# A change to a kernel

A Trainium2 kernel in raw Bass. Each change is traced through the code before it is run; then its result is given, and at the end why.

## The inputs

From the reference program:

~~~python
kernel_name = 'mk_audio_tower_d1_tok_audfeat2048_r4_40c506'
~~~

The reference program's inputs, by name, type and shape:

~~~text
x: float32 [64, 4096, 1]
L0_tok_W: float32 [512, 128]
L0_tok_b: float32 [512]
L0_attn_Wq: float32 [3, 512, 512]
L0_attn_Wk: float32 [3, 512, 512]
L0_attn_Wv: float32 [3, 512, 512]
L0_attn_fc_w: float32 [512, 512]
L0_attn_fc_b: float32 [512]
L0_ffn_gate_w: float32 [512, 8]
L0_ffn_w1: float32 [8, 512, 448]
L0_ffn_w2: float32 [8, 448, 512]
L0_ffn_w3: float32 [8, 512, 448]
L0_ffn_sw1: float32 [512, 448]
L0_ffn_sw2: float32 [448, 512]
L0_ffn_sw3: float32 [512, 448]
L0_ffn_expert_bias: float32 [8]
~~~

## The kernel

This version passes the check below. Parts that the changes do not touch are left out, as marked.

~~~python
import concourse.bass as bass
from concourse import mybir
from contextlib import ExitStack
BATCH, SAMPLES = 64, 4096
PATCH, STRIDE = 128, 64
SEQ = (SAMPLES - PATCH) // STRIDE + 1
PAD_SEQ = 64
DIM, HEADS, HID, EXPERTS, TOPK = 512, 3, 448, 8, 2
P, LOG_P = 128, 7
TOKENS = BATCH * PAD_SEQ
TILES = TOKENS // P
KT = DIM // P
HB = HID // KT
SLOT_TILES = (TOKENS * TOPK + EXPERTS * (P - 1)) // P
# ... lines 15 to 23 stand in the diff
        def sb(name, shape, dt=f32):
            return ctx.enter_context(nc.sbuf_tensor(name, shape, dt))
# ... lines 26 to 110 stand in the diff
        z, prob, choice, iota_e, eq, oh1, oh2, M, incl, pos = (te() for _ in range(10))
        tmp = te()
# ... lines 113 to 117 left out
        totals, ntiles, ends, starts = (words(EXPERTS) for _ in range(4))
# ... lines 119 to 130 left out
        te_sum = words(SLOT_TILES, parts=1)
        bank = [ctx.enter_context(nc.psum_tensor(f"bank{i}", [P, DIM], f32)) for i in range(8)]
# ... lines 133 to 138 stand in the diff
        s_issue = sem("s_issue")
        s_const = sem("s_const")
        s_pc = sem("s_pc")
        s_dv = sem("s_dv")
# ... lines 143 to 167 stand in the diff
        def _(sp):
            sp.dma_start(A_T[:, :, 0:PATCH], tokW.rearrange("(k p) q -> p k q", p=P)).then_inc(s_tok, 16)
            with nc.allow_non_contiguous_dma(reason="512 words of bias, one in a channel's partition"):
                sp.dma_start(A_T[:, :, PATCH:A1], tokb.rearrange("(k p a) -> p k a", p=P, a=1)).then_inc(s_tok, 16)
            for m, w in enumerate((WqT, WkT, WvT)):
                for h in range(HEADS):
# ... lines 174 to 196 stand in the diff
            def link(ins):
                n[0] += 1
                ins.then_inc(s_pc, 1)
                pool.wait_ge(s_pc, n[0])
# ... lines 201 to 207 left out
            link(nc.gpsimd.memset(neg_half[:], -0.5))
# ... lines 209 to 222 stand in the diff
                pool.dma_start(patches[:, 0:PATCH], patch_rows(i * P, P)).then_inc(s_patch, 16)
            pool.dma_start(patches[:, 0:PATCH], patch_rows(0, P)).then_inc(s_patch, 16)
            def stores(i):
                pool.wait_ge(T["t_acc"], i + 1)
                pool.dma_start(out_t[bass.ds(i, 1)].rearrange("a p d -> (a p) d"), acc[:]).then_inc(s_accst, 16)
            def store_xn(i):
                pool.wait_ge(T["t_xn"], i + 1)
                pool.dma_start(xn_t[bass.ds(i, 1)].rearrange("a p d -> (a p) d"), xn[:]).then_inc(s_xnst, 16)
            def powers(i):
                pool.wait_ge(T["t_vare"], i + 1)
                nc.gpsimd.tensor_tensor(rstd[:], varsum[:], neg_half[:], ALU.pow).then_inc(T["t_rstd"], 1)
# ... lines 234 to 288 left out
                nc.gpsimd.tensor_copy(score[c][:], slot_score[:, bass.ds(j, 1)]).then_inc(R["e_idx"], 1)
# ... lines 290 to 297 left out
                nc.gpsimd.tensor_copy(s_idx[:], slot_idx[:, bass.ds(j, 1)]).then_inc(R["e_sidx"], 1)
# ... lines 299 to 319 left out
        def _(act_e):
            A = nc.scalar.activation
            for n in range(3 * HEADS * KT):
                act_e.wait_ge(s_wa, n + 1)
                A(qkvA[:, n // KT, n % KT, :], bank[n % 8][:, 0:A1], ACT.Copy).then_inc(s_wae, 1)
            for h in range(HEADS):
                act_e.wait_ge(s_gf, h + 1)
                b = 4 * (h % 2)
                A(GT[:, h, :], bank[b][:, 0:P], ACT.Copy)
# ... lines 329 to 351 stand in the diff
                    act_e.wait_ge(T["t_nmx"], a + 1)
                    for h in range(HEADS):
                        ins = A(ex[:, h, :], s2[:, h, :], ACT.Exp, bias=nmx[:, h:h + 1], scale=rscale[:, 0:1],
# ... lines 355 to 365 stand in the diff
                    act_e.wait_ge(T["t_xn"], a + 1)
                    if ffn:
                        act_e.wait_ge(T["t_acc"], a)
                    A(h2[:], bank[4][:], ACT.Copy).then_inc(T["t_h2sb"], 1)
            act_e.wait_ge(s_const, 1)
# ... lines 371 to 377 left out
            act_e.wait_ge(r_ez, 1)
            A(prob[:], z[:], ACT.Exp).then_inc(r_exp, 1)
# ... lines 380 to 386 stand in the diff
                act_e.wait_ge(R["e_idx"], j + 1)
                act_e.wait_ge(R["e_act"], j)
# ... lines 389 to 395 stand in the diff
            h_out(0)
# ... lines 397 to 407 left out
        def _(dve):
            V = nc.vector
            n = [0]
            def link(ins):
                n[0] += 1
                ins.then_inc(s_dv, 1)
                dve.wait_ge(s_dv, n[0])
# ... lines 415 to 418 left out
            V.tensor_tensor(bc2[:].unsqueeze(2), A_T[:, :, PATCH:A1], A_T[:, :, PATCH:A1], ALU.mult).then_inc(s_cen, 1)
            dve.wait_ge(s_sps, 1)
            V.tensor_scalar(S[:], bank[1][:, 0:A1], 1.0 / DIM, None, ALU.mult)
# ... lines 422 to 436 stand in the diff
                    V.tensor_scalar(varsum[:], varsum[:], s00e[:, 0:1], None, ALU.add).then_inc(T["t_vare"], 1)
                    dve.wait_ge(T["t_rstd"], a + 1)
# ... lines 439 to 444 stand in the diff
                    dve.wait_ge(T["t_csb"], a + 1)
                    dve.wait_ge(T["t_scps"], a + 1)
                    step("t_s1", a, V.tensor_tensor(
                        s1[:], bank[2][:, 0:HEADS * PAD_SEQ].rearrange("p (h n) -> p h n", h=HEADS)[:, :, 0:SEQ],
                        c_sb[:].unsqueeze(2).broadcast_to([P, HEADS, SEQ]), ALU.add))
                    dve.wait_ge(T["t_rbc"], a + 1)
                    step("t_s2", a, V.tensor_tensor(
                        s2[:], s1[:], Rbc[:, 0:SEQ].unsqueeze(1).broadcast_to([P, HEADS, SEQ]), ALU.mult))
                    step("t_mx", a, V.reduce_max(mx[:], s2[:], axis=AX.X))
                    dve.wait_ge(T["t_rm"], a + 1)
                    V.tensor_scalar(nmx[:], mx[:], rscale[:, 0:1], -1.0, ALU.mult, ALU.mult).then_inc(T["t_nmx"], 1)
                if ffn:
# ... lines 457 to 462 stand in the diff
                    step("t_winv", a, V.tensor_scalar(winv[:], winv[:], rmask[:, 0:1], None, ALU.mult))
# ... lines 464 to 468 left out
                if ffn:
                    dve.wait_ge(T["t_sact"], f + 1)
# ... lines 471 to 479 stand in the diff
                    dve.wait_ge(s_const, 1)
                    dve.wait_ge(T["t_stats"], a + 1)
                    step("t_aggr", a, V.bn_aggr(aggr[:], stats[:]))
                    V.tensor_scalar(var2[:], aggr[:, 1:2], EPS, None, ALU.add).then_inc(T["t_var2"], 1)
# ... lines 484 to 492 left out
                    V.tensor_tensor(acc[:], bank[5][:], h2[:], ALU.add).then_inc(T["t_acc"], 1)
# ... lines 494 to 533 left out
            link(V.tensor_scalar(totals[:], incl[:, TILES - 1, :], float(P - 1), None, ALU.add))
            link(V.tensor_copy(int_e[:], totals[:]))
            link(V.tensor_scalar(int_e[:], int_e[:], LOG_P, None, ALU.logical_shift_right))
            link(V.tensor_copy(ntiles[:], int_e[:]))
            link(V.tensor_tensor_scan(ends[:], z[:, 0, :], ntiles[:], 0.0, ALU.mult, ALU.add))
            link(V.tensor_tensor(starts[:], ends[:], ntiles[:], ALU.subtract))
            link(V.tensor_tensor(incl[:], incl[:], tmp[:], ALU.subtract))
            link(V.tensor_tensor(incl[:], incl[:], rank_ps, ALU.add))
# ... lines 542 to 553 left out
            link(V.tensor_tensor(te_cmp[:], iota_s[0:1, :].unsqueeze(2).broadcast_to([1, SLOT_TILES, EXPERTS]),
# ... lines 555 to 560 stand in the diff
                cols = bass.ds((2 * g + b) * CG, CG)
# ... lines 562 to 580 left out
            V.tensor_copy(slot_score[:], bank[2][:, SLOT_TILES:2 * SLOT_TILES]).then_inc(r_done, 1)
            def gate(t, c):
                j = 2 * t + c
                dve.wait_ge(R["e_gate"], j + 1)
                dve.wait_ge(R["e_h3ps"], j + 1)
                dve.wait_ge(R["e_htps"], j)
# ... lines 587 to 604 stand in the diff
            MM = nc.tensor.matmul
            pe.wait_ge(s_tok, 32)
            pe.wait_ge(s_const, 1)
# ... lines 608 to 617 left out
            for n in range(3 * HEADS * KT):
# ... lines 619 to 626 left out
                ins.then_inc(s_wa, 1)
            pe.wait_ge(s_wae, 3 * HEADS * KT)
            pe.wait_ge(s_fc, 16)
# ... lines 630 to 636 stand in the diff
                                      (bank[b + 1][0:1, 0:1], QA[:, :, P:A1], KA[:, :, P:A1]),
# ... lines 638 to 640 left out
                ins.then_inc(s_gf, 1)
# ... lines 642 to 651 stand in the diff
                nc.tensor.transpose(bank[0][:, 0:P], patches[:, 0:P], ident[:]).then_inc(T["t_pt"], 1)
# ... lines 653 to 662 stand in the diff
                        ins = nc.tensor.transpose(bank[7][:, k * P:(k + 1) * P], xn[:, k * P:(k + 1) * P], ident[:])
                    ins.then_inc(T["t_xtps"], 1)
                if attend:
                    for h in range(HEADS):
                        ins = MM(bank[1][:, h * P:(h + 1) * P], GT[:, h, :], PT[:], start=True, stop=True)
                    ins.then_inc(T["t_ups"], 1)
# ... lines 669 to 677 stand in the diff
                        q = slice(half * PAD_SEQ, (half + 1) * PAD_SEQ)
# ... lines 679 to 686 stand in the diff
                            ins = MM(bank[2][q, h * PAD_SEQ:(h + 1) * PAD_SEQ], U[:, h, q], PT[:, q],
# ... lines 688 to 701 stand in the diff
                       start=True, stop=True)
                    for h in range(HEADS):
                        ins = MM(bank[1][0:HEADS, HEADS * P:(HEADS + 1) * P], onehot_h[:, h, :], mixw[:, h, :],
# ... lines 705 to 728 stand in the diff
            with pe.Fori(1, TILES - 2) as i:
# ... lines 730 to 751 left out
            nc.tensor.transpose(bank[3][:, 0:P], ident[:], ident[:]).then_inc(r_list, 1)
            pe.wait_ge(r_done, 1)
# ... lines 754 to 797 stand in the diff
            with pe.Fori(1, SLOT_TILES // 2) as t:
                slot_tile(t, 0)
# ... lines 800 to 806 stand in the diff
    import concourse.bacc as bacc
# ... lines 808 to 820 stand in the diff
    args = [nc.dram_tensor(f"in_{n}", a.shape, mybir.dt.from_np(a.dtype), kind="ExternalInput").ap()
# ... lines 822 to 827 left out
~~~

## The check

Each version is built for the chip and then run in the instruction-level simulator with its race detector on. The run must end, and the outputs must be finite and agree with the reference within bounds. A version can fail by a data race, a semaphore race, a deadlock, NaN or inf, wrong values, a read of memory that it has not written, or a refusal by the build. The simulator fills memory that was never written with NaN and refuses most reads of bytes that still belong to an earlier tile.

## Change 1, to the kernel above

~~~diff
--- before.py
+++ after.py
@@ -15,9 +15,13 @@
 assert SLOT_TILES % 2 == 1
 EPS = 1e-5
 A1 = PATCH + 1
-W_WORDS = 2 * KT * HID + KT * DIM
-def audio_tower(nc, x, tokWT, tokW, tokb, WqT, WkT, WvT, fcT, fcb, gate_w, w1, w2, w3, sw1, sw2, sw3, ebias, out):
-    f32, u32 = mybir.dt.float32, mybir.dt.uint32
+BLK = 2 * HID + DIM
+CHUNKS = EXPERTS * KT
+assert CHUNKS == TILES
+W_WORDS = KT * BLK
+GW = HID + EXPERTS
+def audio_tower(nc, x, tokWT, tokW, tokb, WqT, WkT, WvT, fcT, fcb, wpack, swpack, ebias, out):
+    f32, f32r, u32 = mybir.dt.float32, mybir.dt.float32r, mybir.dt.uint32
     ALU, ACT, AX = mybir.AluOpType, mybir.ActivationFunctionType, mybir.AxisListType
     ctx = ExitStack()
     with ctx:
@@ -26,85 +30,104 @@
         def sem(name):
             return ctx.enter_context(nc.semaphore(name))
         xn_dram = nc.dram_tensor("xn_rows", [TOKENS + P, DIM], f32, kind="Internal").ap()
-        experts = sb("experts", [P, EXPERTS * W_WORDS])
-        place = [0]
-        def words(n, *dims, parts=P):
-            a = place[0]
-            place[0] += n
-            assert place[0] <= EXPERTS * W_WORDS
-            v = experts[0:parts, a:a + n]
-            if len(dims) == 2:
-                v = v.rearrange("p (a b) -> p a b", a=dims[0])
-            if len(dims) == 3:
-                v = v.rearrange("p (a b c) -> p a b c", a=dims[0], b=dims[1])
-            return v
+        parts_dram = nc.dram_tensor("expert_parts", [CHUNKS, P, 2 * BLK], f32, kind="Internal").ap()
+        def words_of(tensor):
+            place = [0]
+            def words(n, *dims, parts=P):
+                a = place[0]
+                place[0] += n
+                assert place[0] <= tensor.shape[1], (place[0], tensor.shape)
+                v = tensor[0:parts, a:a + n]
+                if len(dims) == 2:
+                    v = v.rearrange("p (a b) -> p a b", a=dims[0])
+                if len(dims) == 3:
+                    v = v.rearrange("p (a b c) -> p a b c", a=dims[0], b=dims[1])
+                return v
+            return words
+        def both(name, shape, dt, name2, shape2, dt2, skip=0):
+            start = (nc.sbuf_base + 31) // 32 * 32
+            return sb(name, shape, dt), nc.alloc_sbuf_tensor_at(name2, shape2, dt2, offset=start + 4 * skip)
+        ring, fold = both("ring", [P, 2 * 2 * W_WORDS], f32r, "fold", [P, 2 * 2 * W_WORDS], f32)
+        words = words_of(fold)
         qkvT = words(3 * HEADS * KT * DIM, 3 * HEADS, KT, DIM)
         fcT_sb = words(KT * DIM, KT, DIM)
+        sw_raw = fold[:, 0:KT * GW + KT * HID + KT * DIM]
+        assert sw_raw.shape[1] <= HEADS * KT * DIM
+        FOLDED = 3 * HEADS * KT * A1 + KT * A1 + A1 + KT
+        cutting, blk_hl = both("cutting", [P, FOLDED], f32, "blk_hl", [P, 2, BLK], f32r, skip=BLK)
+        assert FOLDED >= 3 * BLK
+        words = words_of(cutting)
         qkvA = words(3 * HEADS * KT * A1, 3 * HEADS, KT, A1)
         A_T = words(KT * A1, KT, A1)
-        EARLY = 5
-        assert place[0] <= EARLY * W_WORDS - 2 * A1
         A_mean = words(A1)
         bc2 = words(KT)
-        place[0] = EARLY * W_WORDS
-        sw_sb = words(W_WORDS)
-        sw1_sb = sw_sb[:, 0:KT * HID].rearrange("p (k h) -> p k h", k=KT)
-        sw3_sb = sw_sb[:, KT * HID:2 * KT * HID].rearrange("p (k h) -> p k h", k=KT)
-        sw2_sb = sw_sb[0:HB, 2 * KT * HID:].rearrange("p (k d) -> p k d", k=KT)
-        F = words(HEADS * DIM, HEADS, DIM)
-        tokWT_sb = words(DIM)
-        tail = words(DIM, parts=HEADS + 2)
+        blk_raw = cutting[:, 0:BLK]
+        SW_WORDS = KT * GW + KT * HID + KT * DIM
+        shared, scratch = both("shared", [P, 2 * SW_WORDS], f32r, "scratch", [P, 2 * SW_WORDS], f32)
+        def shared_part(half):
+            o = half * SW_WORDS
+            return (shared[:, o:o + KT * GW].rearrange("p (k h) -> p k h", k=KT),
+                    shared[:, o + KT * GW:o + KT * (GW + HID)].rearrange("p (k h) -> p k h", k=KT),
+                    shared[0:HB, o + KT * (GW + HID):o + SW_WORDS].rearrange("p (k d) -> p k d", k=KT))
+        sw1g_hl, sw3_hl, sw2_hl = zip(shared_part(0), shared_part(1))
+        F_hl = sb("F_hl", [P, 2, HEADS, DIM], f32r)
+        tokWT_hl = sb("tokWT_hl", [P, 2, DIM], f32r)
+        TAIL = HEADS + 2
+        tail = sb("tail", [64 + TAIL, DIM], f32r)
+        y0 = sb("y0", [64 + TAIL, P], f32r)
+        small = sb("small", [P, 3 * P + A1 + 3 * HEADS + 1 + 2 * A1 + P + 4 + 2 * P + 64 + 5 * HEADS + 10 + 9 + 1 + 64 + P + 8])
+        words = words_of(small)
         GT = words(HEADS * P, HEADS, P)
         g_row = words(HEADS)
         g_col = words(HEADS)
         g00 = words(HEADS, parts=1)
+        g00_bc = words(HEADS)
         S = words(A1)
         s00e = words(1)
-        gw_sb = words(KT * EXPERTS, KT, EXPERTS)
         patches = words(A1)
         dots = words(A1)
         PT = words(P)
-        U = words(HEADS * P, HEADS, P)
         varsum, rstd, rscale, rmask = words(1), words(1), words(1), words(1)
         diag = words(P)
         c_sb = words(HEADS)
         Rbc = words(PAD_SEQ)
-        s1 = words(HEADS * SEQ, HEADS, SEQ)
-        s2 = words(HEADS * SEQ, HEADS, SEQ)
         mx, nmx, esum, winv = words(HEADS), words(HEADS), words(HEADS), words(HEADS)
-        ex = words(HEADS * SEQ, HEADS, SEQ)
-        mixw = words(HEADS * P, HEADS, P)
-        YT = words(HEADS * P, HEADS, P)
-        y0 = words(P, parts=HEADS + 2)
-        h2 = words(DIM)
         stats, aggr, var2, rstd2 = words(6), words(2), words(1), words(1)
         neg_half = words(1)
-        xn = words(DIM)
-        xnT = words(DIM, KT, P)
-        gate_t = words(HID)
-        act = words(HID)
-        hT = words(KT * P, KT, P)
-        acc = words(DIM)
         onehot_h = words(HEADS * HEADS, HEADS, HEADS)
         mask = words(1)
         ones1 = words(PAD_SEQ)
         ones_row = words(P, parts=1)
+        PT_hl = sb("PT_hl", [P, 2, P], f32r)
+        U = sb("U", [P, HEADS, P])
+        s1 = sb("s1", [P, HEADS, SEQ])
+        s2 = s1
+        ex = sb("ex", [P, HEADS, SEQ])
+        mixw = sb("mixw", [P, HEADS, P])
+        YT_hl = sb("YT_hl", [P, 2, HEADS, P], f32r)
+        h2 = sb("h2", [P, DIM])
+        xn = sb("xn", [P, DIM])
+        xnT_hl = sb("xnT_hl", [P, 2, KT, P], f32r)
+        gate_t = sb("gate_t", [P, HID])
+        act = sb("act", [P, HID])
+        hT_hl = sb("hT_hl", [P, 2, KT, P], f32r)
+        acc = sb("acc", [P, DIM])
+        tail_raw = acc[0:TAIL, :]
+        tokWT_raw = xn
         ident = sb("ident", [P, P])
         ones = sb("ones", [P, P])
         logits = sb("logits", [P, TILES, EXPERTS])
         slot_idx = sb("slot_idx", [P, SLOT_TILES], u32)
         slot_score = sb("slot_score", [P, SLOT_TILES])
         tile_expert = sb("tile_expert", [1, SLOT_TILES], u32)
+        tile_half = sb("tile_half", [1, SLOT_TILES], u32)
+        first_tile = sb("first_tile", [1, EXPERTS], u32)
         g_idx = [sb(f"g_idx{c}", [P, 1], u32) for c in range(2)]
         s_idx = sb("s_idx", [P, 1], u32)
         score = [sb(f"score{c}", [P, 1]) for c in range(2)]
-        xg = [sb(f"xg{c}", [P, DIM]) for c in range(2)]
-        xgT = sb("xgT", [P, KT, P])
-        rgate = sb("rgate", [P, HID])
-        ract = sb("ract", [P, HID])
-        rhT = sb("rhT", [P, KT, P])
-        y_sb = sb("y_sb", [P, DIM])
-        place[0] = EARLY * W_WORDS
+        xg = [xn, h2]
+        xgT_hl, rgate, ract, rhT_hl, y_sb = xnT_hl, gate_t, act, hT_hl, acc
+        words = words_of(scratch)
         TE = TILES * EXPERTS
         def te():
             return words(TE, TILES, EXPERTS)
@@ -133,6 +156,10 @@
         s_tok, s_fc = sem("s_tok"), sem("s_fc")
         s_qkv = [sem(f"s_qkv{m}") for m in range(3 * HEADS)]
         s_bload, s_patch, s_plast = sem("s_bload"), sem("s_patch"), sem("s_plast")
+        s_sw = sem("s_sw")
+        s_raw, s_cut = sem("s_raw"), sem("s_cut")
+        c_hi, c_lo = sem("c_hi"), sem("c_lo")
+        w_hi, w_lo, w_F = sem("w_hi"), sem("w_lo"), sem("w_F")
         s_expert = sem("s_expert")
         s_zrow, s_xnst, s_accst = sem("s_zrow"), sem("s_xnst"), sem("s_accst")
         s_gather, s_scatter = [sem(f"s_gather{c}") for c in range(2)], sem("s_scatter")
@@ -143,25 +170,19 @@
         s_mean, s_cen, s_sps = sem("s_mean"), sem("s_cen"), sem("s_sps")
         s_bc2, s_ssb, s_wa, s_wae, s_gf, s_gfe = (sem(n) for n in ("s_bc2", "s_ssb", "s_wa", "s_wae", "s_gf", "s_gfe"))
         s_f128, s_folded = sem("s_f128"), sem("s_folded")
-        names = ("t_vare t_var2 t_tanh t_pt t_ptsb t_sps t_cps t_ups t_var t_rstd t_diag t_usb t_csb t_rps t_rbc t_scps t_s1 t_s2 t_mx t_nmx "
+        names = ("t_vare t_var2 t_tanh t_ptlo t_ylo t_xlo t_hlo t_pt t_ptsb t_sps t_cps t_ups t_var t_rstd t_diag t_usb t_csb t_rps t_rbc t_scps t_s1 t_s2 t_mx t_nmx "
                  "t_exp t_rm t_esi t_winv t_mixw t_yps t_ysb t_h2ps t_stats t_aggr t_rstd2 t_xn t_h2sb t_xtps t_xtsb "
-                 "t_gps t_lg t_h1ps t_h3ps t_sact t_act t_htps t_htsb t_ops t_acc").split()
+                 "t_lg t_h1ps t_h3ps t_sact t_act t_htps t_htsb t_ops t_acc").split()
         T = {n: sem(n) for n in names}
         r_exp, r_ez, r_M, r_rank, r_oh, r_ohused, r_list, r_done = (
             sem(n) for n in ("r_exp", "r_ez", "r_M", "r_rank", "r_oh", "r_ohused", "r_list", "r_done"))
-        names = "e_idx e_sidx e_xps e_xsb e_h1ps e_h3ps e_gate e_act e_htps e_htsb e_yps e_ysb".split()
+        names = "e_idx e_sidx e_xps e_xsb e_h1ps e_h3ps e_gate e_act e_htps e_htsb e_yps e_ysb e_xlo e_hlo".split()
         R = {n: sem(n) for n in names}
         block = ctx.enter_context(nc.Block())
-        w1_d = w1.rearrange("e (k p) h -> e p k h", p=P)
-        w3_d = w3.rearrange("e (k p) h -> e p k h", p=P)
-        w2_d = w2.rearrange("e (k p) d -> e p k d", p=HB)
         out_t = out[0:TOKENS, :].rearrange("(t p) d -> t p d", p=P)
         xn_t = xn_dram[0:TOKENS, :].rearrange("(t p) d -> t p d", p=P)
-        def expert_view(e):
-            o = e * W_WORDS
-            return (experts[:, o:o + KT * HID].rearrange("p (k h) -> p k h", k=KT),
-                    experts[:, o + KT * HID:o + 2 * KT * HID].rearrange("p (k h) -> p k h", k=KT),
-                    experts[0:HB, o + 2 * KT * HID:o + W_WORDS].rearrange("p (k d) -> p k d", k=KT))
+        def part(hl, half):
+            return hl[:, half].bitcast(f32)
         def patch_rows(row, n):
             return bass.AP(tensor=x.tensor, offset=row * STRIDE, ap=[[STRIDE, n], [1, PATCH]])
         @block.sync
@@ -174,23 +195,34 @@
                     sp.dma_start(qkvT[:, m * HEADS + h], w[h].rearrange("(k p) d -> p k d", p=P)).then_inc(
                         s_qkv[m * HEADS + h], 16)
             sp.dma_start(fcT_sb[:], fcT.rearrange("(k p) o -> p k o", p=P)).then_inc(s_fc, 16)
-            sp.dma_start(tokWT_sb[:], tokWT[:, :]).then_inc(s_bload, 16)
-            sp.dma_start(tail[HEADS:HEADS + 1, :], tokb.rearrange("(a d) -> a d", a=1)).then_inc(s_bload, 16)
-            sp.dma_start(tail[HEADS + 1:HEADS + 2, :], fcb.rearrange("(a d) -> a d", a=1)).then_inc(s_bload, 16)
-            sp.dma_start(gw_sb[:], gate_w.rearrange("(k p) e -> p k e", p=P)).then_inc(s_bload, 16)
-            sp.dma_start(sw1_sb, sw1.rearrange("(k p) h -> p k h", p=P)).then_inc(s_bload, 16)
-            sp.dma_start(sw3_sb, sw3.rearrange("(k p) h -> p k h", p=P)).then_inc(s_bload, 16)
-            sp.dma_start(sw2_sb, sw2.rearrange("(k p) d -> p k d", p=HB)).then_inc(s_bload, 16)
+            sp.dma_start(tokWT_raw[:], tokWT[:, :]).then_inc(s_bload, 16)
+            sp.dma_start(tail_raw[HEADS:HEADS + 1, :], tokb.rearrange("(a d) -> a d", a=1)).then_inc(s_bload, 16)
+            sp.dma_start(tail_raw[HEADS + 1:TAIL, :], fcb.rearrange("(a d) -> a d", a=1)).then_inc(s_bload, 16)
+            sp.wait_ge(s_wa, HEADS * KT)
+            sp.dma_start(sw_raw, swpack[:, :]).then_inc(s_sw, 16)
             sp.wait_ge(s_folded, 1)
-            for e in range(EARLY):
-                for dst, src in zip(expert_view(e), (w1_d[e], w3_d[e], w2_d[e])):
-                    sp.dma_start(dst, src).then_inc(s_expert, 16)
-                sp.wait_ge(s_expert, 48 * (e + 1))
+            sp.wait_ge(w_lo, 3)
+            sp.dma_start(blk_raw, wpack[0]).then_inc(s_raw, 16)
+            def parts_out(i):
+                sp.wait_ge(c_lo, i + 1)
+                sp.dma_start(parts_dram[bass.ds(i, 1)].rearrange("a p w -> (a p) w"),
+                             blk_hl[:].bitcast(f32).rearrange("p h w -> p (h w)")).then_inc(s_cut, 16)
+            with sp.Fori(0, CHUNKS - 1) as i:
+                parts_out(i)
+                sp.dma_start(blk_raw, wpack[bass.ds(i + 1, 1)].rearrange("a p w -> (a p) w")).then_inc(s_raw, 16)
+            parts_out(CHUNKS - 1)
+            sp.wait_ge(s_cut, 16 * CHUNKS)
+            def load_expert(e):
+                o = (e % 2) * 2 * W_WORDS
+                sp.dma_start(ring[:, o:o + 2 * W_WORDS].bitcast(f32).rearrange("p (k w) -> p k w", k=KT),
+                             parts_dram[e * KT:(e + 1) * KT].rearrange("k p w -> p k w")).then_inc(s_expert, 16)
+                sp.wait_ge(s_expert, 16 * (e + 1))
+            load_expert(0)
+            load_expert(1)
             sp.wait_ge(r_done, 1)
-            for e in range(EARLY, EXPERTS):
-                for dst, src in zip(expert_view(e), (w1_d[e], w3_d[e], w2_d[e])):
-                    sp.dma_start(dst, src).then_inc(s_expert, 16)
-                sp.wait_ge(s_expert, 48 * (e + 1))
+            for e in range(2, EXPERTS):
+                sp.wait_ge(R["e_yps"], sp.value_load(first_tile[0:1, e - 1:e], min_val=1, max_val=SLOT_TILES + 1))
+                load_expert(e)
         @block.gpsimd
         def _(pool):
             n = [0]
@@ -209,14 +241,18 @@
             link(nc.gpsimd.memset(onehot_h[:], 0.0))
             for h in range(HEADS):
                 link(nc.gpsimd.memset(onehot_h[:, h, h:h + 1], 1.0))
-            link(nc.gpsimd.memset(y0[:], 1.0))
+            link(nc.gpsimd.memset(y0[:].bitcast(f32), 0.0))
+            link(nc.gpsimd.memset(y0[0:TAIL, :].bitcast(f32), 1.0))
+            link(nc.gpsimd.memset(y0[32:32 + TAIL, :].bitcast(f32), 1.0))
+            link(nc.gpsimd.memset(tail[:].bitcast(f32), 0.0))
+            link(nc.gpsimd.memset(hT_hl[:].bitcast(f32), 0.0))
             link(nc.gpsimd.memset(mask[:], 1.0))
             for spare in (PAD_SEQ - 1, P - 1):
                 link(nc.gpsimd.affine_select(out=mask[:], in_=mask[:], compare_op=ALU.not_equal, fill=0.0,
                                              base=-spare, pattern=[[0, 1]], channel_multiplier=1))
-            link(nc.gpsimd.memset(y_sb[:], 0.0))
-            pool.dma_start(xn_dram[TOKENS:TOKENS + P, :], y_sb[:]).then_inc(s_zrow, 16)
-            pool.dma_start(out[TOKENS:TOKENS + P, :], y_sb[:]).then_inc(s_zrow, 16)
+            link(nc.gpsimd.memset(h2[:], 0.0))
+            pool.dma_start(xn_dram[TOKENS:TOKENS + P, :], h2[:]).then_inc(s_zrow, 16)
+            pool.dma_start(out[TOKENS:TOKENS + P, :], h2[:]).then_inc(s_zrow, 16)
             pool.wait_ge(s_zrow, 32)
             nc.gpsimd.memset(ones1[:], 1.0).then_inc(s_const, 1)
             def load_patches(i):
@@ -329,23 +365,36 @@
                 A(g_row[:, h:h + 1], bank[b][:, P:A1], ACT.Copy)
                 A(g_col[:, h:h + 1], bank[b][:, 256:257], ACT.Copy)
                 A(g00[0:1, h:h + 1], bank[b + 1][0:1, 0:1], ACT.Copy)
-                A(F[:, h, :], bank[b + 2][:], ACT.Copy, scale=1.0 / HEADS).then_inc(s_gfe, 1)
+                A(F_hl[:, 0, h, :], bank[b + 2][:], ACT.Copy, scale=1.0 / HEADS).then_inc(s_gfe, 1)
+            act_e.wait_ge(s_sw, 16)
+            A(shared[:, 0:SW_WORDS], sw_raw, ACT.Copy).then_inc(w_hi, 1)
+            act_e.wait_ge(s_bload, 16 * 3)
+            A(tokWT_hl[:, 0, :], tokWT_raw[:], ACT.Copy).then_inc(w_hi, 1)
             act_e.wait_ge(s_f128, 1)
-            A(tail[0:HEADS, :], bank[3][0:HEADS, :], ACT.Copy, scale=1.0 / HEADS).then_inc(s_folded, 1)
+            A(g00_bc[:], bank[7][:, 0:HEADS], ACT.Copy)
+            A(tail_raw[0:HEADS, :], bank[3][0:HEADS, :], ACT.Copy, scale=1.0 / HEADS).then_inc(s_folded, 1)
+            act_e.wait_ge(s_folded, 1)
+            act_e.wait_ge(s_const, 1)
+            A(tail[0:TAIL, :], tail_raw, ACT.Copy)
+            A(tail[64:64 + TAIL, :], tail_raw, ACT.Copy).then_inc(w_hi, 1)
             def patches_out(a):
                 act_e.wait_ge(T["t_pt"], a + 1)
-                A(PT[:], bank[0][:, 0:P], ACT.Copy).then_inc(T["t_ptsb"], 1)
+                A(PT[:], bank[0][:, 0:P], ACT.Copy)
+                A(PT_hl[:, 0, :], bank[0][:, 0:P], ACT.Copy).then_inc(T["t_ptsb"], 1)
             def token_tile(i, attend, ffn, more=True):
                 a, f = i + 1, i
                 if ffn:
                     act_e.wait_ge(T["t_xtps"], f + 1)
-                    A(xnT[:], bank[7][:].rearrange("p (k t) -> p k t", k=KT), ACT.Copy).then_inc(T["t_xtsb"], 1)
+                    A(xnT_hl[:, 0], bank[7][:].rearrange("p (k t) -> p k t", k=KT), ACT.Copy).then_inc(T["t_xtsb"], 1)
                 if attend:
                     act_e.wait_ge(T["t_ups"], a + 1)
                     for h in range(HEADS):
                         ins = A(U[:, h, :], bank[1][:, h * P:(h + 1) * P], ACT.Identity, bias=g_col[:, h:h + 1])
                     ins.then_inc(T["t_usb"], 1)
                 if ffn:
+                    act_e.wait_ge(s_raw, 16 * (f + 1))
+                    act_e.wait_ge(s_cut, 16 * f)
+                    A(blk_hl[:, 0, :], blk_raw, ACT.Copy).then_inc(c_hi, 1)
                     act_e.wait_ge(T["t_h1ps"], f + 1)
                     A(gate_t[:], bank[5][:, 0:HID], ACT.Tanh, scale=0.5).then_inc(T["t_tanh"], 1)
                 if attend:
@@ -355,11 +404,13 @@
                                 accum_out=esum[:, h:h + 1])
                     ins.then_inc(T["t_exp"], 1)
                     act_e.wait_ge(T["t_yps"], a + 1)
-                    A(YT[:], bank[3][:, 0:HEADS * P].rearrange("p (h t) -> p h t", h=HEADS), ACT.Copy)
-                    A(y0[0:HEADS, :], bank[1][0:HEADS, HEADS * P:(HEADS + 1) * P], ACT.Copy).then_inc(T["t_ysb"], 1)
+                    A(YT_hl[:, 0], bank[3][:, 0:HEADS * P].rearrange("p (h t) -> p h t", h=HEADS), ACT.Copy)
+                    for q in (0, 32):
+                        ins = A(y0[q:q + HEADS, :], bank[1][0:HEADS, HEADS * P:(HEADS + 1) * P], ACT.Copy)
+                    ins.then_inc(T["t_ysb"], 1)
                 if ffn:
                     act_e.wait_ge(T["t_htps"], f + 1)
-                    A(hT[0:HB], bank[3][0:HB, :].rearrange("p (k t) -> p k t", k=KT), ACT.Copy).then_inc(T["t_htsb"], 1)
+                    A(hT_hl[0:HB, 0], bank[3][0:HB, :].rearrange("p (k t) -> p k t", k=KT), ACT.Copy).then_inc(T["t_htsb"], 1)
                 if attend:
                     if more:
                         patches_out(a + 1)
@@ -380,7 +431,8 @@
             def x_out(j):
                 act_e.wait_ge(R["e_xps"], j + 1)
                 act_e.wait_ge(R["e_h3ps"], j)
-                A(xgT[:], bank[0][:].rearrange("p (k t) -> p k t", k=KT), ACT.Copy).then_inc(R["e_xsb"], 1)
+                act_e.wait_ge(R["e_xlo"], j)
+                A(xgT_hl[:, 0], bank[0][:].rearrange("p (k t) -> p k t", k=KT), ACT.Copy).then_inc(R["e_xsb"], 1)
             def silu(t, c):
                 j = 2 * t + c
                 act_e.wait_ge(R["e_h1ps"], j + 1)
@@ -389,7 +441,8 @@
                 A(rgate[:], bank[1][:, 0:HID], ACT.Silu, scale=score[c][:, 0:1]).then_inc(R["e_gate"], 1)
             def h_out(j):
                 act_e.wait_ge(R["e_htps"], j + 1)
-                A(rhT[0:HB], bank[3][0:HB, :].rearrange("p (k t) -> p k t", k=KT), ACT.Copy).then_inc(R["e_htsb"], 1)
+                act_e.wait_ge(R["e_hlo"], j)
+                A(rhT_hl[0:HB, 0], bank[3][0:HB, :].rearrange("p (k t) -> p k t", k=KT), ACT.Copy).then_inc(R["e_htsb"], 1)
             x_out(0)
             silu(0, 0)
             x_out(1)
@@ -422,15 +475,29 @@
             V.tensor_scalar(s00e[:], bank[2][:, 0:1], EPS, None, ALU.add).then_inc(s_ssb, 1)
             dve.wait_ge(s_ssb, 1)
             dve.wait_ge(s_const, 1)
+            for h in range(HEADS):
+                dve.wait_ge(s_gfe, h + 1)
+                V.scalar_tensor_tensor(out=F_hl[:, 1, h, :], in0=bank[4 * (h % 2) + 2][:], scalar=1.0 / HEADS,
+                                       in1=part(F_hl, 0)[:, h, :], op0=ALU.mult, op1=ALU.subtract).then_inc(w_F, 1)
+            dve.wait_ge(w_hi, 1)
+            V.tensor_tensor(shared[:, SW_WORDS:], sw_raw, shared[:, 0:SW_WORDS].bitcast(f32),
+                            ALU.subtract).then_inc(w_lo, 1)
+            dve.wait_ge(w_hi, 2)
+            V.tensor_tensor(tokWT_hl[:, 1, :], tokWT_raw[:], part(tokWT_hl, 0), ALU.subtract).then_inc(w_lo, 1)
+            dve.wait_ge(w_hi, 3)
+            V.tensor_tensor(tail[32:32 + TAIL, :], tail_raw, tail[0:TAIL, :].bitcast(f32), ALU.subtract).then_inc(w_lo, 1)
+            dve.wait_ge(w_lo, 3)
             def token_tile(i, attend, ffn):
                 a, f = i + 1, i
                 def step(name, at, ins):
                     ins.then_inc(T[name], 1)
                     dve.wait_ge(T[name], at + 1)
                 if attend:
+                    dve.wait_ge(T["t_ptsb"], a + 1)
+                    V.tensor_tensor(PT_hl[:, 1, :], bank[0][:, 0:P], part(PT_hl, 0), ALU.subtract).then_inc(T["t_ptlo"], 1)
                     dve.wait_ge(T["t_sps"], a + 1)
                     dve.wait_ge(T["t_cps"], a + 1)
-                    V.tensor_copy(c_sb[:], bank[0][:, 384:384 + HEADS]).then_inc(T["t_csb"], 1)
+                    V.tensor_tensor(c_sb[:], bank[0][:, 384:384 + HEADS], g00_bc[:], ALU.add).then_inc(T["t_csb"], 1)
                     step("t_var", a, V.tensor_tensor_reduce(out=dots[:], in0=bank[0][:, P:P + A1], in1=patches[:],
                                                             scale=1.0, scalar=0.0, op0=ALU.mult, op1=ALU.add,
                                                             accum_out=varsum[:]))
@@ -439,6 +506,10 @@
                     V.tensor_scalar(diag[:], ident[:], rstd[:, 0:1], None, ALU.mult).then_inc(T["t_diag"], 1)
                     V.tensor_scalar(rscale[:], rstd[:], float(DIM) ** -0.5, None, ALU.mult)
                     V.tensor_tensor(rmask[:], rstd[:], mask[:], ALU.mult).then_inc(T["t_rm"], 1)
+                if ffn:
+                    dve.wait_ge(T["t_xtsb"], f + 1)
+                    V.tensor_tensor(xnT_hl[:, 1], bank[7][:].rearrange("p (k t) -> p k t", k=KT), part(xnT_hl, 0),
+                                    ALU.subtract).then_inc(T["t_xlo"], 1)
                 if attend:
                     dve.wait_ge(T["t_rps"], a + 1)
                     V.tensor_copy(Rbc[:], bank[0][:, 448:448 + PAD_SEQ]).then_inc(T["t_rbc"], 1)
@@ -457,6 +528,8 @@
                     dve.wait_ge(T["t_tanh"], f + 1)
                     V.scalar_tensor_tensor(out=act[:], in0=gate_t[:], scalar=1.0, in1=bank[5][:, 0:HID],
                                            op0=ALU.add, op1=ALU.mult).then_inc(T["t_sact"], 1)
+                    V.tensor_copy(logits[:, bass.ds(f, 1), :].rearrange("p a e -> p (a e)"),
+                                  bank[5][:, HID:GW]).then_inc(T["t_lg"], 1)
                 if attend:
                     dve.wait_ge(T["t_exp"], a + 1)
                     step("t_esi", a, V.reciprocal(winv[:], esum[:]))
@@ -471,9 +544,18 @@
                     dve.wait_ge(T["t_h3ps"], f + 1)
                     V.scalar_tensor_tensor(out=act[:], in0=bank[6][:, 0:HID], scalar=0.5, in1=act[:],
                                            op0=ALU.mult, op1=ALU.mult).then_inc(T["t_act"], 1)
-                    dve.wait_ge(T["t_gps"], f + 1)
-                    V.tensor_copy(logits[:, bass.ds(f, 1), :].rearrange("p a e -> p (a e)"),
-                                  bank[2][:, 256:256 + EXPERTS]).then_inc(T["t_lg"], 1)
+                    dve.wait_ge(c_hi, f + 1)
+                    V.tensor_tensor(blk_hl[:, 1, :], blk_raw, part(blk_hl, 0), ALU.subtract).then_inc(c_lo, 1)
+                if attend:
+                    dve.wait_ge(T["t_ysb"], a + 1)
+                    V.tensor_tensor(YT_hl[:, 1], bank[3][:, 0:HEADS * P].rearrange("p (h t) -> p h t", h=HEADS),
+                                    part(YT_hl, 0), ALU.subtract)
+                    V.tensor_tensor(y0[64:64 + HEADS, :], bank[1][0:HEADS, HEADS * P:(HEADS + 1) * P],
+                                    y0[0:HEADS, :].bitcast(f32), ALU.subtract).then_inc(T["t_ylo"], 1)
+                if ffn:
+                    dve.wait_ge(T["t_htsb"], f + 1)
+                    V.tensor_tensor(hT_hl[0:HB, 1], bank[3][0:HB, :].rearrange("p (k t) -> p k t", k=KT),
+                                    hT_hl[0:HB, 0].bitcast(f32), ALU.subtract).then_inc(T["t_hlo"], 1)
                 if attend:
                     dve.wait_ge(T["t_h2ps"], a + 1)
                     V.bn_stats(stats[:], bank[4][:]).then_inc(T["t_stats"], 1)
@@ -555,6 +637,8 @@
                                  ends[0:1, :].unsqueeze(1).broadcast_to([1, SLOT_TILES, EXPERTS]), ALU.is_ge))
             link(V.reduce_sum(te_sum[:], te_cmp[:], axis=AX.X))
             link(V.tensor_scalar(tile_expert[:], te_sum[:], float(EXPERTS - 1), None, ALU.min))
+            link(V.tensor_scalar(tile_half[:], tile_expert[:], 1, None, ALU.bitwise_and))
+            link(V.tensor_scalar(first_tile[:], starts[0:1, :], 1.0, None, ALU.add))
             lowf = low[:].rearrange("p k t -> p (k t)")
             hif, valf, probf = (v[:].rearrange("p k t -> p (k t)") for v in (hi, val, prob_k))
             def onehot_rows(g, b):
@@ -587,18 +671,34 @@
                 V.scalar_tensor_tensor(out=ract[:], in0=bank[2][:, 0:HID], scalar=score[c][:, 0:1], in1=rgate[:],
                                        op0=ALU.mult, op1=ALU.mult).then_inc(R["e_act"], 1)
             def y_out(j):
-                dve.wait_ge(R["e_yps"], j + 1)
+                dve.wait_ge(R["e_yps"], j + 2)
                 dve.wait_ge(s_scatter, 16 * j)
                 V.tensor_copy(y_sb[:], bank[4][:]).then_inc(R["e_ysb"], 1)
+            def x_lo(j):
+                dve.wait_ge(R["e_xsb"], j + 1)
+                V.tensor_tensor(xgT_hl[:, 1], bank[0][:].rearrange("p (k t) -> p k t", k=KT), part(xgT_hl, 0),
+                                ALU.subtract).then_inc(R["e_xlo"], 1)
+            def h_lo(j):
+                dve.wait_ge(R["e_htsb"], j + 1)
+                V.tensor_tensor(rhT_hl[0:HB, 1], bank[3][0:HB, :].rearrange("p (k t) -> p k t", k=KT),
+                                rhT_hl[0:HB, 0].bitcast(f32), ALU.subtract).then_inc(R["e_hlo"], 1)
+            x_lo(0)
             gate(0, 0)
+            x_lo(1)
+            h_lo(0)
             gate(0, 1)
+            x_lo(2)
             y_out(0)
             with dve.Fori(1, SLOT_TILES // 2) as t:
                 for c in range(2):
+                    h_lo(2 * t + c - 1)
                     gate(t, c)
+                    x_lo(2 * t + c + 1)
                     y_out(2 * t + c - 1)
+            h_lo(SLOT_TILES - 2)
             gate(SLOT_TILES // 2, 0)
             y_out(SLOT_TILES - 2)
+            h_lo(SLOT_TILES - 1)
             y_out(SLOT_TILES - 1)
         @block.tensor
         def _(pe):
@@ -630,7 +730,7 @@
             for h in range(HEADS):
                 QA, KA, VA = qkvA[:, h], qkvA[:, HEADS + h], qkvA[:, 2 * HEADS + h]
                 if h >= 2:
-                    pe.wait_ge(s_gfe, h - 1)
+                    pe.wait_ge(w_F, h - 1)
                 b = 4 * (h % 2)
                 for dst, lhs, rhs in ((bank[b][:, 0:A1], KA[:, :, 0:P], QA[:, :, :]),
                                       (bank[b][:, 256:257], QA[:, :, 0:P], KA[:, :, P:A1]),
@@ -642,10 +742,18 @@
             for k in range(KT):
                 ins = MM(bank[3][0:HEADS, :], qkvA[:, 2 * HEADS:3 * HEADS, k, P], fcT_sb[:, k, :],
                          start=k == 0, stop=k == KT - 1)
-            ins.then_inc(s_f128, 1)
             pe.wait_ge(s_gfe, HEADS)
-            pe.wait_ge(s_folded, 1)
-            pe.wait_ge(s_bload, 16 * 7)
+            MM(bank[7][:, 0:HEADS], ones_row[0:1, :], g00[0:1, :], start=True, stop=True).then_inc(s_f128, 1)
+            pe.wait_ge(w_F, HEADS)
+            pe.wait_ge(w_lo, 3)
+            def products(dst, pairs, lo_ready, start=True, stop=True):
+                for n, (x, w) in enumerate(pairs):
+                    MM(dst, x[0], w[0], start=start and n == 0, stop=False)
+                    MM(dst, x[0], w[1], start=False, stop=False)
+                lo_ready()
+                for n, (x, w) in enumerate(pairs):
+                    ins = MM(dst, x[1], w[0], start=False, stop=stop and n == len(pairs) - 1)
+                return ins
             def transpose_patches(a):
                 pe.wait_ge(s_patch, 16 * a + 16)
                 pe.wait_ge(T["t_rbc"], a)
@@ -653,10 +761,9 @@
             def token_tile(i, attend, ffn, more=True):
                 a, f = i + 1, i
                 if attend:
-                    pe.wait_ge(T["t_ptsb"], a + 1)
+                    pe.wait_ge(T["t_ptlo"], a + 1)
                     MM(bank[0][:, P:P + A1], PT[:], S[:], start=True, stop=True).then_inc(T["t_sps"], 1)
-                    MM(bank[0][:, 384:384 + HEADS], PT[:], g_row[:], start=True, stop=False)
-                    MM(bank[0][:, 384:384 + HEADS], ones_row[0:1, :], g00[0:1, :], start=False, stop=True).then_inc(T["t_cps"], 1)
+                    MM(bank[0][:, 384:384 + HEADS], PT[:], g_row[:], start=True, stop=True).then_inc(T["t_cps"], 1)
                 if ffn:
                     pe.wait_ge(T["t_xn"], f + 1)
                     for k in range(KT):
@@ -669,9 +776,9 @@
                 if ffn:
                     pe.wait_ge(T["t_xtsb"], f + 1)
                     pe.wait_ge(T["t_acc"], f)
-                    for k in range(KT):
-                        ins = MM(bank[5][:, 0:HID], xnT[:, k, :], sw1_sb[:, k, :], start=k == 0, stop=k == KT - 1)
-                    ins.then_inc(T["t_h1ps"], 1)
+                    x_parts = [(xnT_hl[:, 0, k, :], xnT_hl[:, 1, k, :]) for k in range(KT)]
+                    products(bank[5][:, 0:GW], [(x_parts[k], [w[:, k, :] for w in sw1g_hl]) for k in range(KT)],
+                             lambda: pe.wait_ge(T["t_xlo"], f + 1)).then_inc(T["t_h1ps"], 1)
                 if attend:
                     pe.wait_ge(T["t_diag"], a + 1)
                     for half in range(2):
@@ -679,8 +786,6 @@
                         ins = MM(bank[0][q, 448:448 + PAD_SEQ], ones1[:], diag[:, q], start=True, stop=True)
                     ins.then_inc(T["t_rps"], 1)
                     pe.wait_ge(T["t_usb"], a + 1)
-                    if ffn:
-                        pe.wait_ge(T["t_lg"], f)
                     for h in range(HEADS):
                         for half in range(2):
                             q = slice(half * PAD_SEQ, (half + 1) * PAD_SEQ)
@@ -688,14 +793,8 @@
                                      start=True, stop=True)
                     ins.then_inc(T["t_scps"], 1)
                 if ffn:
-                    for k in range(KT):
-                        ins = MM(bank[6][:, 0:HID], xnT[:, k, :], sw3_sb[:, k, :], start=k == 0, stop=k == KT - 1)
-                    ins.then_inc(T["t_h3ps"], 1)
-                    if attend:
-                        pe.wait_ge(T["t_s1"], a + 1)
-                    for k in range(KT):
-                        ins = MM(bank[2][:, 256:256 + EXPERTS], xnT[:, k, :], gw_sb[:, k, :], start=k == 0, stop=k == KT - 1)
-                    ins.then_inc(T["t_gps"], 1)
+                    products(bank[6][:, 0:HID], [(x_parts[k], [w[:, k, :] for w in sw3_hl]) for k in range(KT)],
+                             lambda: None).then_inc(T["t_h3ps"], 1)
                 if attend:
                     pe.wait_ge(T["t_mixw"], a + 1)
                     MM(bank[3][:, 0:HEADS * P], patches[:, 0:P], mixw[:].rearrange("p h t -> p (h t)"),
@@ -705,24 +804,26 @@
                                  start=h == 0, stop=h == HEADS - 1)
                     ins.then_inc(T["t_yps"], 1)
                     pe.wait_ge(T["t_h2sb"], a)
-                    MM(bank[4][:], PT[:], tokWT_sb[:], start=True, stop=False)
-                    pe.wait_ge(T["t_ysb"], a + 1)
+                    products(bank[4][:], [([PT_hl[:, n, :] for n in range(2)], [tokWT_hl[:, n, :] for n in range(2)])],
+                             lambda: None, stop=False)
+                    pe.wait_ge(T["t_ylo"], a + 1)
                 if ffn:
                     pe.wait_ge(T["t_act"], f + 1)
                     for k in range(KT):
                         ins = nc.tensor.transpose(bank[3][0:HB, k * P:(k + 1) * P], act[:, k * HB:(k + 1) * HB], ident[:])
                     ins.then_inc(T["t_htps"], 1)
                 if attend:
-                    for h in range(HEADS):
-                        MM(bank[4][:], YT[:, h, :], F[:, h, :], start=False, stop=False)
-                    MM(bank[4][:], y0[0:HEADS + 2, :], tail[:], start=False, stop=True).then_inc(T["t_h2ps"], 1)
+                    products(bank[4][:], [([YT_hl[:, n, h, :] for n in range(2)], [F_hl[:, n, h, :] for n in range(2)])
+                                          for h in range(HEADS)], lambda: None, start=False, stop=False)
+                    MM(bank[4][:], y0[:], tail[:], start=False, stop=True).then_inc(T["t_h2ps"], 1)
                     if more:
                         transpose_patches(a + 1)
                 if ffn:
                     pe.wait_ge(T["t_htsb"], f + 1)
-                    for k in range(KT):
-                        ins = MM(bank[5][:], hT[0:HB, k, :], sw2_sb[:, k, :], start=k == 0, stop=k == KT - 1)
-                    ins.then_inc(T["t_ops"], 1)
+                    pe.wait_ge(T["t_lg"], f + 1)
+                    products(bank[5][:], [([hT_hl[0:HB, n, k, :] for n in range(2)], [w[:, k, :] for w in sw2_hl])
+                                          for k in range(KT)],
+                             lambda: pe.wait_ge(T["t_hlo"], f + 1)).then_inc(T["t_ops"], 1)
             transpose_patches(0)
             token_tile(-1, True, False)
             token_tile(0, True, True)
@@ -754,44 +855,48 @@
             def transpose_rows(t, c):
                 j = 2 * t + c
                 pe.wait_ge(s_gather[c], 16 * t + 16)
-                pe.wait_ge(R["e_xsb"], j)
+                pe.wait_ge(R["e_xlo"], j)
                 for k in range(KT):
                     ins = nc.tensor.transpose(bank[0][:, k * P:(k + 1) * P], xg[c][:, k * P:(k + 1) * P], ident[:])
                 ins.then_inc(R["e_xps"], 1)
-            def up(j, e, third, dst, done):
-                for k in range(KT):
-                    o = e * W_WORDS + (third * KT + k) * HID
-                    ins = MM(dst[:, 0:HID], xgT[:, k, :], experts[:, bass.ds(o, HID)], start=k == 0, stop=k == KT - 1)
-                ins.then_inc(done, 1)
+            def weights(half, k, offset, n, parts=P):
+                o = half * (2 * W_WORDS) + k * 2 * BLK + offset
+                return [ring[0:parts, bass.ds(o + m * BLK, n)] for m in range(2)]
+            def up(j, half, offset, dst, done):
+                products(dst[:, 0:HID], [([xgT_hl[:, n, k, :] for n in range(2)], weights(half, k, offset, HID))
+                                         for k in range(KT)],
+                         lambda: pe.wait_ge(R["e_xlo"], j + 1)).then_inc(done, 1)
             def transpose_hidden(j):
                 pe.wait_ge(R["e_act"], j + 1)
+                pe.wait_ge(R["e_hlo"], j)
                 for k in range(KT):
                     ins = nc.tensor.transpose(bank[3][0:HB, k * P:(k + 1) * P], ract[:, k * HB:(k + 1) * HB], ident[:])
                 ins.then_inc(R["e_htps"], 1)
-            def down(j, e):
+            def down(j, half):
                 pe.wait_ge(R["e_htsb"], j + 1)
                 pe.wait_ge(R["e_ysb"], j)
-                for k in range(KT):
-                    o = e * W_WORDS + 2 * KT * HID + k * DIM
-                    ins = MM(bank[4][:], rhT[0:HB, k, :], experts[0:HB, bass.ds(o, DIM)], start=k == 0, stop=k == KT - 1)
-                ins.then_inc(R["e_yps"], 1)
-            def expert_of(j):
-                return pe.value_load(tile_expert[0:1, bass.ds(j, 1)], min_val=0, max_val=EXPERTS - 1)
+                products(bank[4][:], [([rhT_hl[0:HB, n, k, :] for n in range(2)], weights(half, k, 2 * HID, DIM, parts=HB))
+                                      for k in range(KT)],
+                         lambda: pe.wait_ge(R["e_hlo"], j + 1)).then_inc(R["e_yps"], 1)
+            def half_of(j):
+                return pe.value_load(tile_half[0:1, bass.ds(j, 1)], min_val=0, max_val=1)
             def slot_tile(t, c, before=True, after=True):
                 j = 2 * t + c
-                e = expert_of(j)
-                pe.wait_ge(s_expert, 48 * e + 48)
+                e = pe.value_load(tile_expert[0:1, bass.ds(j, 1)], min_val=0, max_val=EXPERTS - 1)
+                half = half_of(j)
+                pe.wait_ge(s_expert, 16 * e + 16)
                 pe.wait_ge(R["e_xsb"], j + 1)
                 if before:
                     pe.wait_ge(R["e_act"], j)
-                up(j, e, 0, bank[1], R["e_h1ps"])
+                up(j, half, 0, bank[1], R["e_h1ps"])
                 if before:
                     transpose_hidden(j - 1)
-                up(j, e, 1, bank[2], R["e_h3ps"])
+                up(j, half, HID, bank[2], R["e_h3ps"])
                 if after:
                     transpose_rows(t + c, 1 - c)
                 if before:
-                    down(j - 1, expert_of(j - 1))
+                    down(j - 1, half_of(j - 1))
+            nc.tensor.transpose(bank[4][:, 0:P], ident[:], ident[:]).then_inc(R["e_yps"], 1)
             transpose_rows(0, 0)
             slot_tile(0, 0, before=False)
             slot_tile(0, 1)
@@ -800,7 +905,7 @@
                 slot_tile(t, 1)
             slot_tile(SLOT_TILES // 2, 0, after=False)
             transpose_hidden(SLOT_TILES - 1)
-            down(SLOT_TILES - 1, expert_of(SLOT_TILES - 1))
+            down(SLOT_TILES - 1, half_of(SLOT_TILES - 1))
 def kernel(x, L0_tok_W, L0_tok_b, L0_attn_Wq, L0_attn_Wk, L0_attn_Wv, L0_attn_fc_w, L0_attn_fc_b, L0_ffn_gate_w,
            L0_ffn_w1, L0_ffn_w2, L0_ffn_w3, L0_ffn_sw1, L0_ffn_sw2, L0_ffn_sw3, L0_ffn_expert_bias):
     import numpy as np
@@ -808,13 +913,25 @@
     from concourse.bass_utils import run_bass_kernel_spmd
     def t(a):
         return np.ascontiguousarray(np.swapaxes(np.asarray(a), -1, -2))
+    w1, w2, w3 = (np.asarray(w) for w in (L0_ffn_w1, L0_ffn_w2, L0_ffn_w3))
+    wpack = np.zeros((EXPERTS, KT, P, BLK), w1.dtype)
+    wpack[..., 0:HID] = w1.reshape(EXPERTS, KT, P, HID)
+    wpack[..., HID:2 * HID] = w3.reshape(EXPERTS, KT, P, HID)
+    wpack[:, :, 0:HB, 2 * HID:] = w2.reshape(EXPERTS, KT, HB, DIM)
+    wpack = wpack.reshape(CHUNKS, P, BLK)
+    swpack = np.zeros((P, KT * (GW + HID + DIM)), w1.dtype)
+    up = swpack[:, 0:KT * GW].reshape(P, KT, GW)
+    up[..., 0:HID] = np.asarray(L0_ffn_sw1).reshape(KT, P, HID).transpose(1, 0, 2)
+    up[..., HID:] = np.asarray(L0_ffn_gate_w).reshape(KT, P, EXPERTS).transpose(1, 0, 2)
+    swpack[:, 0:KT * GW] = up.reshape(P, KT * GW)
+    swpack[:, KT * GW:KT * (GW + HID)] = np.asarray(L0_ffn_sw3).reshape(KT, P, HID).transpose(1, 0, 2).reshape(P, KT * HID)
+    swpack[0:HB, KT * (GW + HID):] = np.asarray(L0_ffn_sw2).reshape(KT, HB, DIM).transpose(1, 0, 2).reshape(HB, KT * DIM)
     arrays = {
         "x": np.ascontiguousarray(np.asarray(x).reshape(-1)),
         "tokWT": t(L0_tok_W), "tokW": np.asarray(L0_tok_W), "tokb": np.asarray(L0_tok_b),
         "WqT": t(L0_attn_Wq), "WkT": t(L0_attn_Wk), "WvT": t(L0_attn_Wv), "fcT": t(L0_attn_fc_w),
-        "fcb": np.asarray(L0_attn_fc_b), "gate_w": np.asarray(L0_ffn_gate_w),
-        "w1": np.asarray(L0_ffn_w1), "w2": np.asarray(L0_ffn_w2), "w3": np.asarray(L0_ffn_w3),
-        "sw1": np.asarray(L0_ffn_sw1), "sw2": np.asarray(L0_ffn_sw2), "sw3": np.asarray(L0_ffn_sw3),
+        "fcb": np.asarray(L0_attn_fc_b),
+        "wpack": wpack, "swpack": swpack,
         "ebias": np.asarray(L0_ffn_expert_bias),
     }
     nc = bacc.Bacc("TRN2", target_bir_lowering=False, num_devices=1)
~~~

### Trace

1. The diff, in order.
- Constants: `BLK`=1408, `CHUNKS`=32=`TILES`, `W_WORDS`=5632, `GW`=456.
- SBUF: `ring`/`fold`, `cutting`/`blk_hl` and `shared`/`scratch` alias pairs; hi/lo `f32r` tensors; `xg=[xn,h2]`, `y_sb=acc`, `s2=s1`.
- Semaphores: `s_sw s_raw s_cut c_hi c_lo w_hi w_lo w_F`, the `t_*lo` set, `e_xlo`, `e_hlo`; `t_gps` goes.
- SP: raw shared weights, 32 chunks out to `parts_dram`, a two-half ring with waits on `e_yps`.
- Pool: memsets of `y0`, `tail`, `hT_hl`, `h2`.
- ACT: hi copies. DVE: lo subtractions, `tile_half`, `first_tile`, and `y_out` waits `j + 2`.
- PE: `products`, `g00` into bank 7, gate logits in bank 5, a dummy transpose into bank 4.
- Host: `wpack`, `swpack`.

2. Space in bytes.
- ring 90112, cutting 5293 words = 21172, shared 45312: 156596.
- F_hl 12288, tokWT_hl 4096, tail 2048, y0 512, small 1468 words = 5872: 181412.
- PT_hl 1024, U 1536, s1 and ex 1512, mixw 1536, YT_hl 3072, h2 and xn 4096, xnT_hl 4096, gate_t and act 3584, hT_hl 4096, acc 2048: 208012.
- ident and ones 1024, logits 1024, four slot arrays 1136, first_tile 32, five one-word tensors padded to 160: 211388. About 70 more is padding.
- The Trainium skill gives about 208 KiB = 212992 usable, so the printed tensors fit by about 1.5 KiB. The `small` views printed total 1336 of 1468 words. The `scratch` sum needs left-out lines.

3. Aliases inside the pairs.
- `sw_raw` is 1824+1792+2048 = 5664 words, inside the first three matrices (6144). SP waits `s_wa, HEADS * KT` = 12, so PE has consumed `qkvT[0..2]`.
- `blk_hl` covers words 1408..4223 of `cutting`, all `qkvA` (4644 words). SP waits `s_folded` and `w_lo, 3` before loading `blk_raw`; `s_folded` follows `s_f128`, which PE now raises after every fold product.
- `ring` is loaded only after `s_cut` reaches 512, long after `fold` is dead.

4. Fold.
- DVE reads bank `4*(h%2)+2` after `s_gfe, h+1`. For h=2 PE waits `w_F, h - 1` = 1, so bank 2 is free of both readers.
- The new product writes bank 7, outside banks 4 to 6, after `s_gfe, HEADS`, with `g00` written. ACT reads it after `s_f128`; DVE reads `g00_bc` after `w_hi, 3`.
- `tail_raw` rows 3 and 4 come from the `s_bload` DMAs (48, all three) and rows 0 to 2 from ACT, which waits on its own `s_folded` before copying.

5. The 69-row product. `y0` rows 0..4 hold Yhi,1,1; rows 32..36 the same; rows 64..66 Ylo and 67,68 zero. `tail` rows 0..4 are hi, 32..36 lo, 64..68 hi. The sum is hi·hi + hi·lo + lo·hi, with biases once. Rows between are zeroed in both, so no NaN enters. All those memsets precede `s_const`, which ACT and DVE await.

6. Chunk pipeline. At f=0 ACT waits `s_raw` 16 and `s_cut` 0, writes hi; DVE waits `c_hi` 1, writes lo. SP waits `c_lo` 1, stores chunk 0 and loads chunk 1. At f=1 ACT needs `s_cut` 16 before overwriting `blk_hl`, so only one store is in flight. The loop ends at i=30, loading chunk 31; `parts_out(31)` follows. Neither DMA semaphore has two transfers in flight.

7. Token-tile banks.
- Bank 0: two ACT reads, then DVE after `t_ptsb`, then PE after `t_ptlo`.
- Bank 7: ACT, DVE after `t_xtsb`, PE held by `t_xlo`.
- Banks 1 and 3: ACT `t_ysb`, DVE `t_ylo`, then PE transposes into bank 3; DVE `t_hlo` precedes the end of `t_ops`.
- Bank 5: tanh by ACT, then `t_sact` and `t_lg` on DVE; PE waits `t_lg, f + 1` before the down product.
- Does dropping the `t_lg` and `t_s1` waits expose bank 2? Scores at a+1 come after PE passed `t_mixw` of a, which follows `t_s1` on DVE. It closes there.

8. Does the DVE order deadlock? It runs ptlo, c, var, diag, xlo, R, scores, sact/lg, mixw, act, c_lo, ylo, hlo, h2ps. PE runs sps, cps, xtps, ups, h1 (needs xlo), rps, scps, h3, mix, `t_ylo`, `t_act`, htps, h2ps, then down (needs hlo). `t_h2ps` precedes the down product and DVE reaches hlo before h2ps, with htps already issued. No cycle. ACT waits on `s_raw` f only behind `c_lo` of f-1, from the previous DVE tile.

9. In-place `s2 = s1`: each `step` waits. ACT's exp of tile a is finished, since DVE waited `t_exp`, before s1 of a+1.

10. Ring. Expert e overwrites half e%2, last used by e-2, whose tiles end at `starts[e-1]-1`. With the dummy, tile j done means `e_yps` = j+2, so `starts[e-1]+1` is required, and `first_tile` holds exactly that. SP reads it after `r_done`.
- Could the load wait for a down product queued behind the upload it feeds? If expert e-1 has a tile, the needed down is j-2 or earlier, issued in slot j-1. Only an empty expert e-1 gives the cycle: up(j) waits for e, e waits for down(j-1). With 8192 assignments over 8 experts, an empty one would need strongly skewed routing, which nothing printed shows.
- Layout: chunk e*4+k holds [hi|lo]; `weights` reads `k * 2 * BLK + offset + m * BLK`. It matches, w3 at 448 and w2 at 896.

11. Routed tiles.
- Tile 0: x_lo(0), gate 0 after h3ps 1, x_lo(1) after ACT's x_out(1).
- Slot 1: up(1) needs `e_xlo` 2, then transpose_hidden(0); h_lo(0) follows h_out(0), gate 1, x_lo(2) after rows(2), down(0), y_out(0) at `e_yps` 2.
- Middle t=1, c=0: h_lo(1) needs transpose_hidden(1) in slot 2, whose up needs `e_xlo` 3, already given.
- Last: the loop's final x_lo is 70, then h_lo(69), gate 70, y_out(69) at 71, h_lo(70), y_out(70) at 72 = 71 tiles plus the dummy. All counts meet.
- `rhT_hl` hi of j is written after `e_htps` j+1, and PE issues transpose_hidden(j) after down(j-1).

12. `y_sb = acc`: y_out(0) writes bytes that the last `stores` DMA reads. The printed chain from Pool is s_gather, PE, `e_yps`; whether Pool waits the last `s_accst` before the first gather lies in left-out lines. The same holds for `xn` and `s_xnst`, though the gather reads `xn_dram` and so needs that store complete.

13. Legality. DMAs use `bitcast(f32)`, so they do not cast, as HWDGE requires. The two SBUF inputs of each subtraction start at partition 0. No instruction takes two PSUM inputs. Omitted lo·lo terms are tiny.

14. Weighing: every printed chain closes. The riskiest access is the ring overwrite, closed by `sp.wait_ge(R["e_yps"], sp.value_load(first_tile...` together with the dummy increment. What remains is the unseen `s_accst` wait (a race), the tight space and an empty expert. The forecast is a pass.

Verdict before the run: it passes the check (chance of passing: 73 in 100).

### Result

The version deadlocked.

~~~text
DeadlockException: Deadlock detected!
simulate(): machine quiescent with 6 timeline(s) still parked — deadlock:
  Core 0: PE waits for SP, SP waits for PE.
  The program has branches, so an instruction said to be still to come may never run.
  Core 0: PE is stuck at I-2637 (RegisterAlu, just before kernel.py:751): s_expert (Sem122) is 64 and must be >= 128. SP I-137 (DMACopy, kernel.py:217) would add 16, but SP is stuck at it; 3 more instructions would add to it.
  Core 0: SP is stuck at I-137 (DMACopy, kernel.py:217): e_yps (Sem210) is 65 and must be >= 66. PE I-2606 (Matmult, kernel.py:755) adds 1 on each pass of its loop, and PE is stuck in that loop at I-2637; 3 more instructions would add to it.
  Core 0: DVE is stuck at I-1242 (TensorTensor, kernel.py:683): e_htsb (Sem209) is 64 and must be >= 65. ACT I-722 (Activation, kernel.py:445) adds 1 on each pass of its loop, and ACT is stuck in that loop at I-736; 3 more instructions would add to it.
  Core 0: PL is stuck at I-389 (EventSemaphore, just before kernel.py:338): e_ysb (Sem211) is 64 and must be >= 65. DVE I-1240 (TensorCopy, kernel.py:676) adds 1 on each pass of its loop, and DVE is stuck in that loop at I-1242; 3 more instructions would add to it.
  Core 0: ACT is stuck at I-736 (EventSemaphore, just before kernel.py:445): e_htps (Sem208) is 64 and must be >= 65. PE I-2457 (Matmult, kernel.py:873) adds 1 on each pass of its loop, and PE is stuck in that loop at I-2637; 3 more instructions would add to it.
~~~

## Trying a fix

Step 10 named this cycle. `s_expert` 64 against 128 is tile 65 asking for expert 7; SP's `e_yps` 65 against 66 is expert 4's load needing `down(64)`, queued behind that upload. Each `down(j - 1)` must precede the `s_expert` wait; skipping empty loads would leave same-half neighbours stuck.

~~~diff
--- before.py
+++ after.py
@@ -883,18 +883,15 @@
             def slot_tile(t, c, before=True, after=True):
                 j = 2 * t + c
+                pe.wait_ge(R["e_xsb"], j + 1)
+                if before:
+                    transpose_hidden(j - 1)
+                    down(j - 1, half_of(j - 1))
                 e = pe.value_load(tile_expert[0:1, bass.ds(j, 1)], min_val=0, max_val=EXPERTS - 1)
                 half = half_of(j)
                 pe.wait_ge(s_expert, 16 * e + 16)
-                pe.wait_ge(R["e_xsb"], j + 1)
-                if before:
-                    pe.wait_ge(R["e_act"], j)
                 up(j, half, 0, bank[1], R["e_h1ps"])
-                if before:
-                    transpose_hidden(j - 1)
                 up(j, half, HID, bank[2], R["e_h3ps"])
                 if after:
                     transpose_rows(t + c, 1 - c)
-                if before:
-                    down(j - 1, half_of(j - 1))
             nc.tensor.transpose(bank[4][:, 0:P], ident[:], ident[:]).then_inc(R["e_yps"], 1)
             transpose_rows(0, 0)
~~~

Loading expert e needs downs only through `starts[e-1]-1`, and all are now issued before any tile waits for e. `transpose_hidden` still supplies the `e_act` wait. `down(j - 1)` needs `e_ysb` j-1, hence `down(j - 2)` and the scatter of j-3, both independent of `up(j)`. Counts are unchanged. Left-out ACT and Pool loops likely agree. Tail tiles on expert 7, and unseen waits around reused `acc` and `xn`, remain risks; a pass is likelier. Chance of passing: 84 in 100.

The patched version passed the check.

The run confirms that the reordered `slot_tile` ends with values in bounds on these inputs; it was not run on a chip. The patch cures the cycle for any empty expert. It gives up an overlap in each slot after the first: `up(j)` and `transpose_rows` now stand behind the waits of `down(j - 1)`. The forecast's "Left-out ACT and Pool loops likely agree" was a guess, which this run bears out.

## Why change 1 failed

The deciding rule comes from the code: each load from expert 2 on waits for the down product of the last tile before expert e-1, so that product must not be queued behind a wait for expert e or a later one.

The old kernel kept all experts resident, and its loads never waited on `e_yps`. A chip running the failing version would hang too (not run), since the waits cannot be met.

The trace in hindsight. The forecast went wrong in weighing step 10, whose account of the cycle is right. Step 14 left that cycle as a remaining risk, because "nothing printed shows" skewed routing. Nothing printed excluded it either.

`ntiles` is the expert's count plus `P - 1`, shifted right by `LOG_P`, which is 0 for an empty expert, and `te_sum` counts every end at or below j, so `tile_expert` jumps past empty ones. The clamp to `EXPERTS - 1` also sends spare slots beyond the last real tile to expert 7. There are 71 slots and as few as 64 real tiles, so even a spare slot can ask for expert 7, though that closes the cycle only when expert 6 is empty. In this run the awaited 66 gives `starts[3]` = 65, and tile 65 asks for expert 7, so experts 3 to 6 are empty. The messages do not show whether tile 65 is real or spare.

Step 11's "All counts meet" held only if every `s_expert` wait was met, and step 14's "every printed chain closes" contradicts step 10. Step 12's open question about `acc` and `s_accst` did not surface in the patched version's run; the deciding lines are left out.

To carry over. When resident weights become a ring refilled on consumer progress, run the wait with an empty group and with the spare tail slots. A cycle that depends on data stays open until a printed line excludes that data.
